# Folding the butterfly stages into the FFN weights in place, with the up and down folds interleaved and the cross-chunk scaling moved to the Scalar engine

A Trainium2 kernel in Tile, reviewed for correctness before it was run.

## The reference

~~~python
import numpy as np
import jax
import jax.numpy as jnp
def _softmax(x, axis=-1):
    return jax.nn.softmax(x, axis=axis)
def _gelu(x):
    return jax.nn.gelu(x, approximate=True)
def _silu(x):
    return jax.nn.silu(x)
def _sigmoid(x):
    return jax.nn.sigmoid(x)
def _layernorm(x, axis=-1, eps=1e-05):
    m = jnp.mean(x, axis=axis, keepdims=True)
    v = jnp.var(x, axis=axis, keepdims=True)
    return (x - m) / jnp.sqrt(v + eps)
def _scatter_add(tgt, idx, src, axis=0):
    return tgt.at[idx].add(src)
def _segment_sum(src, seg, n):
    return jax.ops.segment_sum(src, seg, n)
kernel_name = 'mk_seq_postln_d1_jaxref_r4_9f0d09'
def setup_inputs(seed: int=0):
    np.random.seed(seed)
    _w = jnp.asarray
    def _L0_attn_setup():
        import jax, jax.numpy as jnp
        import numpy as np
        NUM_HEADS = 16
        LORA_SCALE = 32.0 / 8.0
        ROPE_BASE = 10000.0
        def make_sincos(seq_len, dim):
            pos = jnp.arange(seq_len, dtype=jnp.float32)
            i = jnp.arange(0, dim, 2, dtype=jnp.float32) / dim
            theta = pos[:, None] / ROPE_BASE ** i[None, :]
            return (jnp.sin(theta), jnp.cos(theta))
        def apply_rope(x, sin, cos):
            x_even = x[..., 0::2]
            x_odd = x[..., 1::2]
            rot_even = x_even * cos - x_odd * sin
            rot_odd = x_even * sin + x_odd * cos
            return jnp.stack([rot_even, rot_odd], axis=-1).reshape(x.shape)
        key = jax.random.key(seed)
        ks = jax.random.split(key, 9)
        B, T, D, R = (4, 512, 256, 8)
        s = 1.0 / np.sqrt(D)
        return {'query': jax.random.normal(ks[0], (B, T, D), dtype=jnp.float32), 'wq': jax.random.normal(ks[1], (D, D), dtype=jnp.float32) * s, 'wk': jax.random.normal(ks[2], (D, D), dtype=jnp.float32) * s, 'wv': jax.random.normal(ks[3], (D, D), dtype=jnp.float32) * s, 'wo': jax.random.normal(ks[4], (D, D), dtype=jnp.float32) * s, 'Aq': jax.random.normal(ks[5], (D, R), dtype=jnp.float32) * s, 'Bq': jax.random.normal(ks[6], (R, D), dtype=jnp.float32) * 0.01, 'Av': jax.random.normal(ks[7], (D, R), dtype=jnp.float32) * s, 'Bv': jax.random.normal(ks[8], (R, D), dtype=jnp.float32) * 0.01}
    _L0_attn_in = _L0_attn_setup()
    def _L0_ffn_setup():
        import jax, jax.numpy as jnp
        import numpy as np
        D_MODEL = 256
        EXPANSION = 4
        D_HIDDEN = D_MODEL * EXPANSION
        NUM_STAGES = int(np.log2(D_HIDDEN))
        def butterfly(y, weights, dim):
            lead = y.shape[:-1]
            for stage in range(weights.shape[0]):
                s = 2 ** stage
                nb = dim // (2 * s)
                yr = y.reshape(*lead, nb, 2, s)
                a = yr[..., 0, :]
                b = yr[..., 1, :]
                w = weights[stage].reshape(nb, s, 2, 2)
                na = w[..., 0, 0] * a + w[..., 0, 1] * b
                nb2 = w[..., 1, 0] * a + w[..., 1, 1] * b
                y = jnp.stack([na, nb2], axis=-2).reshape(*lead, dim)
            return y
        key = jax.random.key(seed)
        ks = jax.random.split(key, 6)
        B, S = (4, 512)
        x = jax.random.normal(ks[0], (B, S, D_MODEL), jnp.float32)
        W_exp = jax.random.normal(ks[1], (D_MODEL, D_HIDDEN), jnp.float32) * 0.02
        b_exp = jnp.zeros((D_HIDDEN,), jnp.float32)
        up_weights = jax.random.normal(ks[2], (NUM_STAGES, D_HIDDEN // 2, 2, 2), jnp.float32) * 0.02
        up_bias = jnp.zeros((D_HIDDEN,), jnp.float32)
        down_weights = jax.random.normal(ks[3], (NUM_STAGES, D_HIDDEN // 2, 2, 2), jnp.float32) * 0.02
        W_con = jax.random.normal(ks[4], (D_HIDDEN, D_MODEL), jnp.float32) * 0.02
        b_con = jnp.zeros((D_MODEL,), jnp.float32)
        down_bias = jnp.zeros((D_MODEL,), jnp.float32)
        return dict(x=x, W_exp=W_exp, b_exp=b_exp, up_weights=up_weights, up_bias=up_bias, down_weights=down_weights, W_con=W_con, b_con=b_con, down_bias=down_bias)
    _L0_ffn_in = _L0_ffn_setup()
    _d = {'L0_attn_query': _L0_attn_in['query'], 'L0_attn_wq': _L0_attn_in['wq'], 'L0_attn_wk': _L0_attn_in['wk'], 'L0_attn_wv': _L0_attn_in['wv'], 'L0_attn_wo': _L0_attn_in['wo'], 'L0_attn_Aq': _L0_attn_in['Aq'], 'L0_attn_Bq': _L0_attn_in['Bq'], 'L0_attn_Av': _L0_attn_in['Av'], 'L0_attn_Bv': _L0_attn_in['Bv'], 'L0_ffn_W_exp': _L0_ffn_in['W_exp'], 'L0_ffn_b_exp': _L0_ffn_in['b_exp'], 'L0_ffn_up_weights': _L0_ffn_in['up_weights'], 'L0_ffn_up_bias': _L0_ffn_in['up_bias'], 'L0_ffn_down_weights': _L0_ffn_in['down_weights'], 'L0_ffn_W_con': _L0_ffn_in['W_con'], 'L0_ffn_b_con': _L0_ffn_in['b_con'], 'L0_ffn_down_bias': _L0_ffn_in['down_bias']}
    _x0 = _d['L0_attn_query']
    _d['L0_attn_query'] = jax.random.normal(jax.random.fold_in(jax.random.key(seed), 1), (16, 512, 256), dtype=_x0.dtype)
    del _x0
    return _d
def reference(L0_attn_query, L0_attn_wq, L0_attn_wk, L0_attn_wv, L0_attn_wo, L0_attn_Aq, L0_attn_Bq, L0_attn_Av, L0_attn_Bv, L0_ffn_W_exp, L0_ffn_b_exp, L0_ffn_up_weights, L0_ffn_up_bias, L0_ffn_down_weights, L0_ffn_W_con, L0_ffn_b_con, L0_ffn_down_bias):
    def _L0_attn_ref(query, wq, wk, wv, wo, Aq, Bq, Av, Bv):
        import jax, jax.numpy as jnp
        import numpy as np
        NUM_HEADS = 16
        LORA_SCALE = 32.0 / 8.0
        ROPE_BASE = 10000.0
        def make_sincos(seq_len, dim):
            pos = jnp.arange(seq_len, dtype=jnp.float32)
            i = jnp.arange(0, dim, 2, dtype=jnp.float32) / dim
            theta = pos[:, None] / ROPE_BASE ** i[None, :]
            return (jnp.sin(theta), jnp.cos(theta))
        def apply_rope(x, sin, cos):
            x_even = x[..., 0::2]
            x_odd = x[..., 1::2]
            rot_even = x_even * cos - x_odd * sin
            rot_odd = x_even * sin + x_odd * cos
            return jnp.stack([rot_even, rot_odd], axis=-1).reshape(x.shape)
        B, T, D = query.shape
        H = NUM_HEADS
        dh = D // H
        q = query @ wq + query @ Aq @ Bq * LORA_SCALE
        k = query @ wk
        v = query @ wv + query @ Av @ Bv * LORA_SCALE
        def split(x):
            return x.reshape(B, T, H, dh).transpose(0, 2, 1, 3)
        q, k, v = (split(q), split(k), split(v))
        sin, cos = make_sincos(T, dh)
        q = apply_rope(q, sin, cos)
        k = apply_rope(k, sin, cos)
        scores = jnp.einsum('bhqd,bhkd->bhqk', q, k) / jnp.sqrt(jnp.float32(dh))
        causal = jnp.triu(jnp.ones((T, T), dtype=bool), k=1)
        scores = jnp.where(causal[None, None], jnp.float32(-1000000000.0), scores)
        attn = jax.nn.softmax(scores, axis=-1)
        out = jnp.einsum('bhqk,bhkd->bhqd', attn, v)
        out = out.transpose(0, 2, 1, 3).reshape(B, T, D)
        return out @ wo
    def _L0_ffn_ref(x, W_exp, b_exp, up_weights, up_bias, down_weights, W_con, b_con, down_bias):
        import jax, jax.numpy as jnp
        import numpy as np
        D_MODEL = 256
        EXPANSION = 4
        D_HIDDEN = D_MODEL * EXPANSION
        NUM_STAGES = int(np.log2(D_HIDDEN))
        def butterfly(y, weights, dim):
            lead = y.shape[:-1]
            for stage in range(weights.shape[0]):
                s = 2 ** stage
                nb = dim // (2 * s)
                yr = y.reshape(*lead, nb, 2, s)
                a = yr[..., 0, :]
                b = yr[..., 1, :]
                w = weights[stage].reshape(nb, s, 2, 2)
                na = w[..., 0, 0] * a + w[..., 0, 1] * b
                nb2 = w[..., 1, 0] * a + w[..., 1, 1] * b
                y = jnp.stack([na, nb2], axis=-2).reshape(*lead, dim)
            return y
        h = jnp.einsum('bsd,dh->bsh', x, W_exp) + b_exp
        h = butterfly(h, up_weights, D_HIDDEN)
        h = jax.nn.gelu(h + up_bias, approximate=False)
        h = butterfly(h, down_weights, D_HIDDEN)
        y = jnp.einsum('bsh,hd->bsd', h, W_con) + b_con
        return y + down_bias
    x = L0_attn_query
    x = _layernorm(x + _L0_attn_ref(x, L0_attn_wq, L0_attn_wk, L0_attn_wv, L0_attn_wo, L0_attn_Aq, L0_attn_Bq, L0_attn_Av, L0_attn_Bv), axis=-1)
    x = _layernorm(x + _L0_ffn_ref(x, L0_ffn_W_exp, L0_ffn_b_exp, L0_ffn_up_weights, L0_ffn_up_bias, L0_ffn_down_weights, L0_ffn_W_con, L0_ffn_b_con, L0_ffn_down_bias), axis=-1)
    return x
_drawn_inputs = setup_inputs
def setup_inputs(seed=0):
    import zlib
    import numpy as np
    out = dict(_drawn_inputs(seed))
    spreads = {'L0_ffn_b_exp': (0.0, 0.1),
     'L0_ffn_up_bias': (0.0, 0.1),
     'L0_ffn_b_con': (0.0, 0.1),
     'L0_ffn_down_bias': (0.0, 0.1)}
    factors = {'L0_attn_Aq': 3.421, 'L0_attn_Bq': 3.472, 'L0_attn_Av': 3.265, 'L0_attn_Bv': 3.17}
    for name, (base, spread) in spreads.items():
        noise = np.random.default_rng([zlib.crc32(name.encode()), seed]).standard_normal(out[name].shape)
        drawn = base * np.exp(spread * noise) if base else spread * noise
        out[name] = jnp.asarray(drawn.astype(out[name].dtype))
    for name, factor in factors.items():
        out[name] = (out[name] * factor).astype(out[name].dtype)
    return out
~~~

## The kernel before

This version passed the check below.

~~~python
from collections import deque
from contextlib import ExitStack
import numpy as np
import concourse.bass as bass
import concourse.tile as tile
from concourse import mybir
from concourse.masks import make_identity
from concourse._compat import with_exitstack
F32 = mybir.dt.float32
BF16 = mybir.dt.bfloat16
AF = mybir.ActivationFunctionType
ALU = mybir.AluOpType
PSUM = bass.MemoryType.PSUM
P = 128
NH = 16
DH = 16
HG = 32
NG = P // HG
NS = 10
NSP = 7
LN_EPS = 1e-5
MASKED = -float(2**30)
HUGE = 3.0e38
LORA_SCALE = 32.0 / 8.0
QK_SCALE = 1.0 / DH**0.5
BEHIND = 3
@with_exitstack
def decoder_layer(
    ctx: ExitStack,
    tc: tile.TileContext,
    x: bass.AP,
    xT: bass.AP,
    wq: bass.AP,
    wk: bass.AP,
    wv: bass.AP,
    wo: bass.AP,
    lora_in: bass.AP,
    wexpT: bass.AP,
    coef_up: bass.AP,
    coef_dn: bass.AP,
    up_bias: bass.AP,
    wcon: bass.AP,
    b_con: bass.AP,
    down_bias: bass.AP,
    rope: bass.AP,
    stages: bass.AP,
    out: bass.AP,
):
    nc = tc.nc
    B, T, D = x.shape
    NT = T // P
    NC = D // P
    DHID = wcon.shape[0]
    NHC = DHID // P
    DA = D + 1
    NQ = NC * 2
    const = ctx.enter_context(tc.tile_pool(name="const", bufs=1))
    small = ctx.enter_context(tc.tile_pool(name="small", bufs=2))
    ring2 = ctx.enter_context(tc.tile_pool(name="ring2", bufs=2))
    zpool = ctx.enter_context(tc.tile_pool(name="z", bufs=3))
    ppool = ctx.enter_context(tc.tile_pool(name="probs", bufs=3))
    hpool = ctx.enter_context(tc.tile_pool(name="hid", bufs=1))
    ps_w = ctx.enter_context(tc.tile_pool(name="ps_w", bufs=3, space=PSUM))
    ps_a = ctx.enter_context(tc.tile_pool(name="ps_a", bufs=1, space=PSUM))
    ps_b = ctx.enter_context(tc.tile_pool(name="ps_b", bufs=1, space=PSUM))
    ps_pv = ctx.enter_context(tc.tile_pool(name="ps_pv", bufs=1, space=PSUM))
    def bank(name, shape):
        return ps_w.tile(shape, F32, tag="w", name=name)
    wqk = const.tile([P, NC, 2 * D], F32, name="wqk")
    wv_sb = const.tile([P, NC, D], F32, name="wv_sb")
    wo_sb = const.tile([P, NC, D], F32, name="wo_sb")
    rope_sb = const.tile([P, 2, T], F32, name="rope_sb")
    lora = const.tile([8, 4, D], F32, name="lora")
    nc.scalar.dma_start(wqk[:, :, 0:D], wq.rearrange("(c p) e -> p c e", p=P))
    nc.sync.dma_start(lora, lora_in)
    xTs, zs = {}, {}
    def load_xT(b):
        xTs[b] = ring2.tile([P, NC, T], F32, tag="xT", name=f"xT_{b}")
        nc.sync.dma_start(xTs[b], xT[b].rearrange("(c p) t -> p c t", p=P))
    def load_x(b):
        zs[b] = zpool.tile([P, NT, D], F32, tag="z", name=f"z_{b}")
        nc.sync.dma_start(zs[b], x[b].rearrange("(t p) d -> p t d", p=P))
    load_xT(0)
    nc.scalar.dma_start(wqk[:, :, D : 2 * D], wk.rearrange("(c p) e -> p c e", p=P))
    nc.scalar.dma_start(wv_sb, wv.rearrange("(c p) e -> p c e", p=P))
    nc.sync.dma_start(rope_sb, rope)
    early = hpool.tile([P, NHC * T], F32, tag="h", name="early")
    ya = early[:, 0 : NHC * DA].rearrange("p (c d) -> p c d", d=DA)
    stage_bufs = {}
    def load_stages(pair):
        for i in range(2):
            side, c = divmod(2 * pair + i, NHC)
            if pair % 2 == 0:
                buf = small.tile([P, NSP, P], F32, tag="stg", name=f"stg_{side}_{c}")
            else:
                at = NHC * DA + i * NSP * P
                buf = early[:, at : at + NSP * P].rearrange("p (n q) -> p n q", q=P)
            nc.sync.dma_start(buf, stages[:, side, c])
            stage_bufs[side, c] = buf
    load_stages(0)
    nc.scalar.dma_start(ya, wexpT.rearrange("(c p) d -> p c d", p=P))
    load_stages(1)
    coefs = const.tile([P, 2, NS - NSP, NHC, 2], F32, name="coefs")
    ubias = const.tile([P, NHC], F32, name="ubias")
    wdn = const.tile([P, NHC, D], F32, name="wdn")
    bias2 = const.tile([P, 2, D], F32, name="bias2")
    def load_rest():
        nc.sync.dma_start(coefs[:, 0], coef_up)
        nc.sync.dma_start(coefs[:, 1], coef_dn)
        nc.sync.dma_start(ubias, up_bias)
        nc.sync.dma_start(wdn, wcon.rearrange("(c p) d -> p c d", p=P))
        nc.sync.dma_start(wo_sb, wo.rearrange("(c p) e -> p c e", p=P))
        nc.sync.dma_start(bias2[:, 0, :], b_con.partition_broadcast(P))
        nc.sync.dma_start(bias2[:, 1, :], down_bias.partition_broadcast(P))
    yb = const.tile([P, NHC, DA], F32, name="yb")
    wup = yb.rearrange("p c d -> p (c d)")[:, 0 : NC * DHID].rearrange(
        "p (c e) -> p c e", c=NC
    )
    hbias = const.tile([P, NHC], F32, name="hbias")
    causal = const.tile([P, T], F32, name="causal")
    nc.vector.memset(causal, 0.0)
    nc.gpsimd.affine_select(
        out=causal[:, T - P : T],
        in_=causal[:, T - P : T],
        pattern=[[-1, P]],
        compare_op=ALU.is_ge,
        fill=MASKED,
        base=0,
        channel_multiplier=1,
    )
    junk = const.tile([P, T], BF16, name="junk")
    ones_row = const.tile([NG, T], F32, name="ones_row")
    nc.vector.memset(ones_row, 1.0)
    zero_row = const.tile([NG, T], F32, name="zero_row")
    nc.vector.memset(zero_row, 0.0)
    ident = const.tile([P, P], F32, name="ident")
    make_identity(nc, ident)
    power = const.tile([P, NT], F32, name="power")
    nc.gpsimd.memset(power, -0.5)
    for n, w_sb in ((0, wqk), (2, wv_sb)):
        for c in range(NC):
            pl = bank(f"pl_{n}_{c}", [P, D])
            nc.tensor.matmul(
                pl, lora[:, n, c * P : (c + 1) * P], lora[:, n + 1, :], start=True, stop=True
            )
            nc.vector.scalar_tensor_tensor(
                w_sb[:, c, 0:D], pl, LORA_SCALE, w_sb[:, c, 0:D], ALU.mult, ALU.add
            )
    NR = 3
    qz, kz, vaugs, mxs = [], [], [], []
    for r in range(NR):
        qz.append([const.tile([P, 2, T], F32, name=f"qz{r}_{c}") for c in range(NC)])
        kz.append([const.tile([P, 2, T], F32, name=f"kz{r}_{c}") for c in range(NC)])
    for r in range(2):
        vaugs.append(const.tile([P, NT, NH, HG], F32, name=f"vaug{r}"))
    for c in range(NC):
        mxs.append(const.tile([P, NT, P], F32, name=f"mx{c}"))
    def slots(ap, first, count):
        return ap.rearrange("(g i) t -> g i t", i=HG)[:, first : first + count, :]
    def prepare_kz(r, engine):
        for c in range(NC):
            engine.memset(kz[r][c][:, 1, :], 0.0)
            nc.sync.dma_start(
                slots(kz[r][c][:, 1, :], 0, 1), ones_row.rearrange("g (o t) -> g o t", o=1)
            )
    def prepare_mx(c):
        nc.gpsimd.memset(mxs[c], 0.0)
    def prepare_vaug(r):
        nc.gpsimd.memset(vaugs[r][:, :, :, DH:HG], 1.0)
    prepare_kz(0, nc.gpsimd)
    def within_chunk(side, c, y, dst, cols):
        parts = {}
        def begin():
            parts["s"] = stage_bufs[side, c]
            parts["t"] = parts["s"][:, 0, :]
        def multiply(n):
            pb = bank(f"pb_{side}_{c}_{n}", [P, P])
            nc.tensor.matmul(pb, parts["s"][:, n, :], parts["t"], start=True, stop=True)
            t = small.tile([P, P], F32, tag="prod", name=f"prod_{side}_{c}_{n}", bufs=4)
            nc.scalar.copy(t, pb)
            parts["t"] = t
        def apply():
            pb = bank(f"pa_{side}_{c}", [P, cols])
            nc.tensor.matmul(pb, parts["t"], y[:, c, :], start=True, stop=True)
            nc.scalar.copy(dst[:, c, :], pb)
        def idle():
            pass
        yield begin, lambda: multiply(1)
        for n in range(2, NSP):
            yield idle, lambda n=n: multiply(n)
        yield idle, apply
    def in_turn(*tasks):
        return [t for several in zip(*tasks) for t in several]
    def across_chunks(side, s, c, src, dst, cols):
        other = c ^ (1 << (s - NSP))
        parts = {}
        def begin():
            t = small.tile([P, cols], F32, tag="cross", name=f"cross_{side}_{s}_{c}", bufs=3)
            nc.gpsimd.tensor_scalar(
                t, src[:, other, :], coefs[:, side, s - NSP, c, 1:2], None, ALU.mult
            )
            parts["t"] = t
        def rest():
            nc.vector.scalar_tensor_tensor(
                dst[:, c, :], src[:, c, :], coefs[:, side, s - NSP, c, 0:1], parts["t"],
                ALU.mult, ALU.add,
            )
        return begin, rest
    def up_done(d, half):
        pt = bank(f"ptw_{d}_{half}", [P, 4, P])
        for n in range(4):
            nc.tensor.transpose(pt[:, n, :], ya[:, 4 * half + n, d * P : (d + 1) * P], ident)
        nc.vector.tensor_copy(
            wup[:, d, half * 4 * P : (half + 1) * 4 * P],
            pt.rearrange("p n q -> p (n q)"),
        )
    def fold_tasks():
        yd = ya[:, :, 0:D]
        def idle():
            pass
        for c in range(0, NHC, 2):
            yield from in_turn(*(within_chunk(0, i, ya, yb, DA) for i in (c, c + 1)))
            yield idle, lambda c=c: load_stages(c // 2 + 2)
        for s in range(NSP, NS):
            src, dst = (yb, ya) if (s - NSP) % 2 == 0 else (ya, yb)
            for c in range(NHC):
                yield across_chunks(0, s, c, src, dst, DA)
        yield idle, lambda: nc.vector.tensor_add(
            hbias, ya[:, :, D : D + 1].rearrange("p c o -> p (c o)"), ubias
        )
        for d in range(NC):
            for half in range(2):
                yield idle, lambda d=d, half=half: up_done(d, half)
        for n, s in enumerate(range(NS - 1, NSP - 1, -1)):
            src, dst = (wdn, yd) if n % 2 == 0 else (yd, wdn)
            for c in range(NHC):
                yield across_chunks(1, s, c, src, dst, D)
        for c in range(0, NHC, 2):
            yield from in_turn(*(within_chunk(1, i, yd, wdn, D) for i in (c, c + 1)))
            if c < 4:
                yield idle, lambda c=c: load_stages(c // 2 + 6)
        yield idle, lambda: nc.vector.tensor_add(
            bias2[:, 0, :], bias2[:, 0, :], bias2[:, 1, :]
        )
    def project(b, side, c):
        pq = bank(f"pqk_{b}_{side}_{c}", [P, T])
        e = side * D + c * P
        for d in range(NC):
            nc.tensor.matmul(
                pq, wqk[:, d, e : e + P], xTs[b][:, d, :], start=(d == 0), stop=(d == NC - 1)
            )
        own = (qz, kz)[side][b % NR][c][:, 0, :]
        if side == 0:
            nc.vector.tensor_scalar(own, pq, QK_SCALE, None, ALU.mult)
        elif b == 0:
            nc.scalar.copy(own, pq)
        else:
            nc.vector.tensor_copy(own, pq)
        swap = ring2.tile([P, T], F32, tag="swap", name=f"swap_{b}_{side}_{c}", bufs=4)
        for e in range(2):
            nc.sync.dma_start(
                swap.rearrange("(i two) t -> i two t", two=2)[:, e, :],
                own.rearrange("(i two) t -> i two t", two=2)[:, 1 - e, :],
            )
        return swap
    def turn(b, side, c, step):
        swap = state["pr", b, side, c]
        z = (qz, kz)[side][b % NR][c]
        engine = nc.vector if b == 0 and side == 0 else nc.gpsimd
        if step == 0:
            engine.tensor_tensor(z[:, 0, :], z[:, 0, :], rope_sb[:, 0, :], ALU.mult)
            return
        if step == 1:
            engine.tensor_tensor(swap, swap, rope_sb[:, 1, :], ALU.mult)
            return
        engine.tensor_tensor(z[:, 0, :], z[:, 0, :], swap, ALU.add)
        if side == 0:
            nc.sync.dma_start(z[:, 1, :], z[:, 0, :])
            nc.sync.dma_start(
                slots(z[:, 1, :], 0, 1), zero_row.rearrange("g (o t) -> g o t", o=1)
            )
        else:
            for g in range(NG):
                odd = slice(HG * g + DH, HG * (g + 1))
                nc.sync.dma_start(z[odd, 1, :], z[odd, 0, :])
            nc.sync.dma_start(
                slots(z[:, 0, :], DH, 1), ones_row.rearrange("g (o t) -> g o t", o=1)
            )
    def project_v(b, t):
        pv = bank(f"pvv_{b}_{t}", [P, D])
        for d in range(NC):
            nc.tensor.matmul(
                pv,
                xTs[b][:, d, t * P : (t + 1) * P],
                wv_sb[:, d, :],
                start=(d == 0),
                stop=(d == NC - 1),
            )
        nc.scalar.copy(vaugs[b % 2][:, t, :, 0:DH], pv.rearrange("p (h i) -> p h i", i=DH))
    def largest(b, c, par, t, pair, other=0):
        n = (t + 1) * P
        pool, tag = (ps_b, "b") if other else (ps_a, "a")
        ps = pool.tile([P, 2, T], F32, tag=tag, name=f"pm_{b}_{c}_{par}_{t}_{pair}")
        q, k = qz[b % NR][c], kz[b % NR][c]
        mms = []
        for i in range(2):
            g = 2 * pair + i
            rows = slice(HG * g, HG * g + (HG if par else DH))
            mms.append(
                lambda i=i, rows=rows: nc.tensor.matmul(
                    ps[:, i, 0:n],
                    q[rows, par, t * P : n],
                    k[rows, par, 0:n],
                    start=True,
                    stop=True,
                )
            )
        def after():
            for i in range(2):
                g = 2 * pair + i
                col = HG * g + (0 if par else DH)
                nc.vector.tensor_tensor_reduce(
                    out=junk[:, 0:n],
                    in0=ps[:, i, 0:n],
                    in1=causal[:, T - n : T],
                    scale=-1.0,
                    scalar=HUGE,
                    op0=ALU.add,
                    op1=ALU.min,
                    accum_out=mxs[c][:, t, col : col + 1],
                )
        return mms, after
    def place_largest(b, c):
        pt = bank(f"ptm_{b}_{c}", [P, NT, P])
        for t in range(NT):
            nc.tensor.transpose(pt[:, t, :], mxs[c][:, t, :], ident)
        mT = ring2.tile([P, T], F32, tag="mT", name=f"mT_{b}_{c}", bufs=1)
        nc.scalar.copy(mT, pt.rearrange("p t q -> p (t q)"))
        q = qz[b % NR][c]
        nc.sync.dma_start(slots(q[:, 0, :], DH, 1), slots(mT, DH, 1))
        nc.sync.dma_start(slots(q[:, 1, :], 0, 1), slots(mT, 0, 1))
    state = {}
    def weights(b, c, par, k, pair, other=0):
        n = T - k * P
        pool, tag = (ps_a, "a") if other else (ps_b, "b")
        ps = pool.tile([P, 2, T], F32, tag=tag, name=f"pe_{b}_{c}_{par}_{k}_{pair}")
        qt, kt = qz[b % NR][c], kz[b % NR][c]
        if pair == 0:
            state["pT"] = ppool.tile([P, NG, T], F32, tag="pT", name=f"pT_{b}_{c}_{par}_{k}")
        pT = state["pT"]
        mms = []
        for i in range(2):
            g = 2 * pair + i
            rows = slice(HG * g, HG * g + (HG if par else DH + 1))
            mms.append(
                lambda i=i, rows=rows: nc.tensor.matmul(
                    ps[:, i, 0:n],
                    kt[rows, par, k * P : (k + 1) * P],
                    qt[rows, par, k * P : T],
                    start=True,
                    stop=True,
                )
            )
        def after():
            nc.scalar.activation(
                pT[:, 2 * pair : 2 * pair + 2, 0:n], ps[:, :, 0:n], AF.Exp
            )
            nc.gpsimd.affine_select(
                out=pT[:, 2 * pair : 2 * pair + 2, 0:P],
                in_=pT[:, 2 * pair : 2 * pair + 2, 0:P],
                pattern=[[0, 2], [1, P]],
                compare_op=ALU.is_ge,
                fill=0.0,
                base=0,
                channel_multiplier=-1,
            )
        return mms, after, pT
    def weigh(b, c, par, k, pT):
        if k == 0:
            state["po"] = ps_pv.tile([P, T], F32, tag="pv", name=f"po_{b}_{c}_{par}")
        po = state["po"]
        n = T - k * P
        for g in range(NG):
            h = 2 * NG * c + 2 * g + par
            nc.tensor.matmul(
                po[HG * g : HG * (g + 1), k * P : T],
                vaugs[b % 2][:, k, h, :],
                pT[:, g, 0:n],
                start=(k == 0),
                stop=(k == NT - 1),
            )
        if k == NT - 1:
            normalize_heads(b, c, par, po)
    def normalize_heads(b, c, par, po):
        if (c, par) == (0, 0):
            state["o", b] = ring2.tile([P, NT, NH, DH], F32, tag="o", name=f"o_{b}", bufs=1)
        oT = ring2.tile([P, T], F32, tag="oT", name=f"oT_{b}_{c}_{par}")
        nc.scalar.copy(oT, po)
        state["back", b, c, par] = oT
    def turn_back(b, c, par):
        oT = state.pop(("back", b, c, par))
        pt = bank(f"pto_{b}_{c}_{par}", [P, NT, P])
        for t in range(NT):
            nc.tensor.transpose(pt[:, t, :], oT[:, t * P : (t + 1) * P], ident)
        heads = pt.rearrange("p t (g i) -> p t g i", i=HG)
        rec = small.tile([P, NT, NG, 1], F32, tag="rec", name=f"rec_{b}_{c}_{par}")
        nc.vector.reciprocal(rec, heads[:, :, :, DH : DH + 1])
        o = state["o", b].rearrange("p t (c g two) i -> p t c g two i", c=NC, two=2)
        nc.vector.tensor_tensor(
            o[:, :, c, :, par, :],
            heads[:, :, :, 0:DH],
            rec.to_broadcast([P, NT, NG, DH]),
            ALU.mult,
        )
    def turn_heads(b, t):
        of = state["o", b][:, t, :, :].rearrange("p h i -> p (h i)")
        pc = bank(f"ptc_{b}_{t}", [P, NC, P])
        for c in range(NC):
            nc.tensor.transpose(pc[:, c, :], of[:, c * P : (c + 1) * P], ident)
        ocT = small.tile([P, NC, P], F32, tag="ocT", name=f"ocT_{b}_{t}", bufs=3)
        if b + 1 < B:
            nc.scalar.copy(ocT, pc)
        else:
            nc.vector.tensor_copy(ocT, pc)
        state["ocT", b, t] = ocT
    def project_out(b, t):
        ocT = state.pop(("ocT", b, t))
        pw = bank(f"pwo_{b}_{t}", [P, D])
        for c in range(NC):
            nc.tensor.matmul(
                pw, ocT[:, c, :], wo_sb[:, c, :], start=(c == 0), stop=(c == NC - 1)
            )
        z = zs[b]
        nc.vector.tensor_add(z[:, t, :], pw, z[:, t, :])
        stats_of(1, b, t)
    def stats_of(which, b, t):
        if t == 0:
            state["stats", which, b] = small.tile(
                [P, NT, 2], F32, tag=f"stats{which}", name=f"stats{which}_{b}"
            )
        bn = small.tile([P, nc.vector.BN_STATS_DIM], F32, tag="bn", name=f"bn{which}_{b}_{t}")
        nc.vector.bn_stats(bn, zs[b][:, t, :])
        nc.vector.bn_aggr(state["stats", which, b][:, t, :], bn)
    def spread(which, b, t0=0, t1=NT):
        stats = state["stats", which, b]
        if t0 == 0:
            state["norm", which, b] = small.tile(
                [P, 3, NT], F32, tag="norm", name=f"norm{which}_{b}"
            )
        norm = state["norm", which, b]
        ts = slice(t0, t1)
        nc.vector.tensor_scalar(norm[:, 0, ts], stats[:, ts, 1], LN_EPS, None, ALU.add)
        nc.gpsimd.tensor_tensor(norm[:, 1, ts], norm[:, 0, ts], power[:, ts], ALU.pow)
    def centre(which, b, t0=0, t1=NT):
        stats, norm = state["stats", which, b], state["norm", which, b]
        ts = slice(t0, t1)
        nc.vector.scalar_tensor_tensor(
            norm[:, 2, ts], stats[:, ts, 0], -1.0, norm[:, 1, ts], ALU.mult, ALU.mult
        )
        for t in range(t0, t1):
            nc.scalar.activation(
                zs[b][:, t, :],
                zs[b][:, t, :],
                AF.Identity,
                bias=norm[:, 2, t : t + 1],
                scale=norm[:, 1, t : t + 1],
            )
    def turn_x1(b, c):
        if c == 0:
            state["x1T", b] = ring2.tile([P, NC, T], F32, tag="x1T", name=f"x1T_{b}", bufs=1)
        pt = bank(f"pt1_{b}_{c}", [P, NT, P])
        for t in range(NT):
            nc.tensor.transpose(pt[:, t, :], zs[b][:, t, c * P : (c + 1) * P], ident)
        nc.vector.tensor_copy(
            state["x1T", b][:, c, :], pt.rearrange("p t q -> p (t q)")
        )
        if c == NC - 1:
            nc.gpsimd.tensor_tensor(
                zs[b],
                zs[b],
                bias2[:, 0:1, :].to_broadcast([P, NT, D]),
                ALU.add,
            )
    def hidden(b, hc):
        if hc == 0:
            state["h", b] = hpool.tile([P, NHC, T], F32, tag="h", name=f"h_{b}")
        ph = bank(f"ph_{b}_{hc}", [P, T])
        for c in range(NC):
            nc.tensor.matmul(
                ph,
                wup[:, c, hc * P : (hc + 1) * P],
                state["x1T", b][:, c, :],
                start=(c == 0),
                stop=(c == NC - 1),
            )
        h = state["h", b][:, hc, :]
        if b + 1 == B:
            nc.scalar.activation(h, ph, AF.Gelu, bias=hbias[:, hc : hc + 1])
        elif hc % 2 == 0:
            nc.vector.tensor_copy(h, ph)
        else:
            nc.scalar.copy(h, ph)
    def gelus(b):
        h = state["h", b]
        for hc in range(NHC):
            nc.scalar.activation(
                h[:, hc, :], h[:, hc, :], AF.Gelu, bias=hbias[:, hc : hc + 1]
            )
    def contract(b, t, half):
        if half == 0:
            state["py"] = bank(f"py_{b}_{t}", [P, D])
        py = state["py"]
        for hc in range(half * NHC // 2, (half + 1) * NHC // 2):
            nc.tensor.matmul(
                py,
                state["h", b][:, hc, t * P : (t + 1) * P],
                wdn[:, hc, :],
                start=(hc == 0),
                stop=(hc == NHC - 1),
            )
        if half == 1:
            nc.vector.tensor_add(zs[b][:, t, :], py, zs[b][:, t, :])
            stats_of(2, b, t)
    def store(b):
        nc.sync.dma_start(out[b].rearrange("(t p) d -> p t d", p=P), zs[b])
    def finish_tile(b, t):
        spread(2, b, t, t + 1)
        centre(2, b, t, t + 1)
        nc.sync.dma_start(out[b, t * P : (t + 1) * P, :], zs[b][:, t, :])
    per = 2 * NT * NQ
    behind = 2 * NT * BEHIND
    end = B * per + behind
    last = end + 8
    head = 2
    others = {s: [] for s in range(-head, last)}
    holes = {}
    chains = [(c, side) for c in range(NC) for side in range(2)]
    def add(s, f, *args):
        others[s].append(lambda: f(*args))
    def start_projection(b, side, c):
        state["pr", b, side, c] = project(b, side, c)
    for c, side in chains:
        start_projection(0, side, c)
    for c, side in chains:
        for step in range(3):
            add(2 if c and side == 0 else c - head, turn, 0, side, c, step)
    for t in range(NT):
        add(-head + t // 2, project_v, 0, t)
    add(-1, load_rest)
    for r in range(1, NR):
        add(r, prepare_kz, r, nc.gpsimd)
    for i in range(2):
        add(4 + i, prepare_mx, i)
        add(6 + i, prepare_vaug, i)
    for b in range(B):
        s = b * per
        if b > 0:
            for t, at in enumerate((0, 0, 1, 17)):
                add(s + at, project_v, b, t)
        if b + 1 < B:
            add(s, load_xT, b + 1)
            holes.setdefault(s + 10, [])
            for i, (c, side) in enumerate(chains):
                holes[s + 10].append(
                    lambda b=b, side=side, c=c: start_projection(b + 1, side, c)
                )
                for step in range(3):
                    add(s + 11 + 3 * i + step, turn, b + 1, side, c, step)
        add(s + 8, load_x, b)
        add(s + 17, place_largest, b, 0)
        add(s + 33, place_largest, b, 1)
        for n, at in enumerate((35, 43, 54, 59)):
            add(s + at if s + at < end else end + 1, turn_back, b, n // 2, n % 2)
        if b + 1 < B:
            for t in range(NT):
                add(s + (60, 60, 60, 61)[t], turn_heads, b, t)
                add(s + (61, 62, 63, 63)[t], project_out, b, t)
            add(s + 63, spread, 1, b)
            add(s + 64, centre, 1, b)
            for c in range(NC):
                add(s + 66, turn_x1, b, c)
        if b + 2 < B:
            for hc in range(NHC):
                add(s + 67 + hc, hidden, b, hc)
            holes.setdefault(s + 74, []).insert(0, lambda b=b: gelus(b))
            for t in range(NT):
                for half in range(2):
                    at = (76, 78, 80, 82, 84, 88, 89, 90)[2 * t + half]
                    add(s + at, contract, b, t, half)
            add(s + 90, spread, 2, b)
            add(s + 91, centre, 2, b)
            add(s + 91, store, b)
    y, z = B - 2, B - 1
    for hc in range(NHC):
        add(B * per + 3 + 5 * hc // 2, hidden, y, hc)
    add(end + 1, gelus, y)
    for t in range(NT):
        add(end + 2 if t < 3 else end + 3, turn_heads, z, t)
        add(end + 3, project_out, z, t)
    add(end + 3, spread, 1, z)
    add(end + 3, centre, 1, z)
    for t in range(NT):
        for half in range(2):
            add(end + 4, contract, y, t, half)
    add(end + 4, spread, 2, y)
    for c in range(NC):
        add(end + 5, turn_x1, z, c)
    for hc in range(NHC):
        add(end + 5, hidden, z, hc)
    add(end + 6, centre, 2, y)
    add(end + 6, store, y)
    for t in range(NT):
        for half in range(2):
            add(end + 7, contract, z, t, half)
        add(end + 7, finish_tile, z, t)
    fold = list(fold_tasks())
    upto = per * 2
    ahead = 0
    given = 0
    due = deque()
    for s in range(-head, last):
        first, second = [], []
        m, e = s, s - behind
        has_m, has_e = 0 <= m < B * per, 0 <= e < B * per
        for halves in ((0, 1) if has_m != has_e else (0,)):
            if has_m != has_e and s % 2:
                break
            if has_e:
                n, u = divmod(e, 2 * NT)
                b, c, par = n // NQ, n % NQ // 2, n % 2
                k, pair = u // 2, (u + halves) % 2
                mms, after, pT = weights(b, c, par, k, pair, halves)
                first += mms
                second.append(after)
                if pair == 1:
                    due.append((s, (b, c, par, k, pT)))
            if has_m:
                n, u = divmod(m, 2 * NT)
                b, c, par = n // NQ, n % NQ // 2, n % 2
                k, pair = u // 2, (u + halves) % 2
                mms, after = largest(b, c, par, NT - 1 - k, 1 - pair, halves)
                first += mms
                second.append(after)
        for f in first + second:
            f()
        while due and due[0][0] + 2 <= s:
            weigh(*due.popleft()[1])
        for f in others[s]:
            f()
        for f in holes.get(s, ()):
            f()
        to = 5 * (s + head + 1) if s < 0 else 10 + (len(fold) - 10) * (s + 1) // upto
        while given < min(to, len(fold)):
            while ahead < min(given + 3, len(fold)):
                fold[ahead][0]()
                ahead += 1
            fold[given][1]()
            given += 1
def butterfly_coefficients(w, transposed):
    n = 2 * w.shape[1]
    laid = []
    for s in range(NSP, w.shape[0]):
        bit, pair = pairs_of(n, s)
        other = w[s, pair, 1 - bit, bit] if transposed else w[s, pair, bit, 1 - bit]
        laid.append(np.stack([w[s, pair, bit, bit], other], axis=-1))
    laid = np.stack(laid).reshape(-1, n // P, P, 2)
    return np.ascontiguousarray(laid.transpose(2, 0, 1, 3))
def pairs_of(n, s):
    unit = np.arange(n)
    stride = 1 << s
    return (unit >> s) & 1, (unit // (2 * stride)) * stride + unit % stride
def stage_matrices(w, transposed):
    n = 2 * w.shape[1]
    unit = np.arange(n)
    order = range(NSP) if transposed else range(NSP - 1, -1, -1)
    laid = np.zeros((P, n // P, NSP, P), np.float32)
    for place, s in enumerate(order):
        bit, pair = pairs_of(n, s)
        row, chunk = unit % P, unit // P
        partner = row ^ (1 << s)
        straight = transposed if place == 0 else not transposed
        laid[row, chunk, place, row] = w[s, pair, bit, bit]
        if straight:
            laid[row, chunk, place, partner] = w[s, pair, bit, 1 - bit]
        else:
            laid[partner, chunk, place, row] = w[s, pair, bit, 1 - bit]
    return laid
def rope_table(length):
    i = np.arange(0, DH, 2, dtype=np.float32) / np.float32(DH)
    theta = np.arange(length, dtype=np.float32)[:, None] / np.float32(10000.0) ** i[None, :]
    cos, sin = np.cos(theta), np.sin(theta)
    table = np.stack([np.stack([cos, cos], -1), np.stack([-sin, sin], -1)], axis=1)
    table = table.reshape(length, 2, DH).astype(np.float32).transpose(2, 1, 0)
    return np.tile(table, (P // DH, 1, 1))
def kernel(**inputs):
    import concourse.bacc as bacc
    from concourse.bass_utils import run_bass_kernel_spmd
    given = {k: np.asarray(v) for k, v in inputs.items()}
    attn = {k[len("L0_attn_") :]: v for k, v in given.items() if k.startswith("L0_attn_")}
    ffn = {k[len("L0_ffn_") :]: v for k, v in given.items() if k.startswith("L0_ffn_")}
    x = attn["query"]
    feeds = {
        "x": x,
        "xT": x.transpose(0, 2, 1),
        "wq": attn["wq"],
        "wk": attn["wk"],
        "wv": attn["wv"],
        "wo": attn["wo"],
        "lora": np.stack([attn["Aq"].T, attn["Bq"], attn["Av"].T, attn["Bv"]], axis=1),
        "wexpT": np.concatenate([ffn["W_exp"].T, ffn["b_exp"][:, None]], axis=1),
        "coef_up": butterfly_coefficients(ffn["up_weights"], False),
        "coef_dn": butterfly_coefficients(ffn["down_weights"], True),
        "up_bias": ffn["up_bias"].reshape(-1, P).T,
        "wcon": ffn["W_con"],
        "b_con": ffn["b_con"],
        "down_bias": ffn["down_bias"],
        "rope": rope_table(x.shape[1]),
        "stages": np.stack(
            [stage_matrices(ffn["up_weights"], False), stage_matrices(ffn["down_weights"], True)],
            axis=1,
        ),
    }
    nc = bacc.Bacc("TRN2", target_bir_lowering=False, num_devices=1)
    arrays, args = {}, []
    for name, a in feeds.items():
        a = np.ascontiguousarray(a)
        arrays[f"in_{name}"] = a
        args.append(
            nc.dram_tensor(
                f"in_{name}", a.shape, mybir.dt.from_np(a.dtype), kind="ExternalInput"
            ).ap()
        )
    out = nc.dram_tensor("out_y", x.shape, F32, kind="ExternalOutput").ap()
    E = mybir.EngineType
    with tile.TileContext(nc) as tc, tc.manual_schedule(
        engines={E.PE, E.DVE, E.Activation, E.Pool, E.SP}
    ):
        decoder_layer(tc, *args, out)
    r = run_bass_kernel_spmd(nc, [arrays], core_ids=[0])
    return r.results[0]["out_y"]
~~~

## The change

The change folds each butterfly in place in `ya` and `wdn`, so no stage alternates between two buffers any more. The cross-chunk stages run as pairs (`c`, `c | bit`), and their scaling moves from GpSimd to an Identity activation on the Scalar engine. Because the two sides no longer share a buffer, `mixed` spreads the down side's cross-chunk tasks among the up side's within-chunk tasks, then the reverse. `tasks_at` paces the first list up to step `behind` and the second, with weights, up to step `2 * per`.

~~~diff
--- before.py
+++ after.py
@@ -190,59 +190,66 @@
             yield idle, lambda n=n: multiply(n)
         yield idle, apply
     def in_turn(*tasks):
         return [t for several in zip(*tasks) for t in several]
-    def across_chunks(side, s, c, src, dst, cols):
+    def across_chunks(side, s, c, y, cols):
         other = c ^ (1 << (s - NSP))
         parts = {}
         def begin():
             t = small.tile([P, cols], F32, tag="cross", name=f"cross_{side}_{s}_{c}", bufs=3)
-            nc.gpsimd.tensor_scalar(
-                t, src[:, other, :], coefs[:, side, s - NSP, c, 1:2], None, ALU.mult
+            nc.scalar.activation(
+                t, y[:, other, :], AF.Identity, scale=coefs[:, side, s - NSP, c, 1:2]
             )
             parts["t"] = t
         def rest():
             nc.vector.scalar_tensor_tensor(
-                dst[:, c, :], src[:, c, :], coefs[:, side, s - NSP, c, 0:1], parts["t"],
+                y[:, c, :], y[:, c, :], coefs[:, side, s - NSP, c, 0:1], parts["t"],
                 ALU.mult, ALU.add,
             )
         return begin, rest
+    def all_across(side, y, cols):
+        stages = range(NSP, NS) if side == 0 else range(NS - 1, NSP - 1, -1)
+        for s in stages:
+            bit = 1 << (s - NSP)
+            for c in range(NHC):
+                if not c & bit:
+                    yield across_chunks(side, s, c, y, cols)
+                    yield across_chunks(side, s, c | bit, y, cols)
+    def mixed(one, two):
+        one, two = list(one), list(two)
+        keyed = [((i + 0.5) / len(q), n, t) for n, q in enumerate((one, two)) for i, t in enumerate(q)]
+        return [t for _, _, t in sorted(keyed, key=lambda k: k[:2])]
     def up_done(d, half):
         pt = bank(f"ptw_{d}_{half}", [P, 4, P])
         for n in range(4):
             nc.tensor.transpose(pt[:, n, :], ya[:, 4 * half + n, d * P : (d + 1) * P], ident)
         nc.vector.tensor_copy(
             wup[:, d, half * 4 * P : (half + 1) * 4 * P],
             pt.rearrange("p n q -> p (n q)"),
         )
-    def fold_tasks():
-        yd = ya[:, :, 0:D]
-        def idle():
-            pass
-        for c in range(0, NHC, 2):
-            yield from in_turn(*(within_chunk(0, i, ya, yb, DA) for i in (c, c + 1)))
-            yield idle, lambda c=c: load_stages(c // 2 + 2)
-        for s in range(NSP, NS):
-            src, dst = (yb, ya) if (s - NSP) % 2 == 0 else (ya, yb)
-            for c in range(NHC):
-                yield across_chunks(0, s, c, src, dst, DA)
+    def idle():
+        pass
+    def all_within(side, y, cols):
+        for pair in range(NHC // 2):
+            yield from in_turn(
+                *(within_chunk(side, c, y, y, cols) for c in (2 * pair, 2 * pair + 1))
+            )
+            if 4 * side + pair + 2 < NHC:
+                yield idle, lambda n=4 * side + pair + 2: load_stages(n)
+    def fold_end():
+        yield from all_across(0, ya, DA)
         yield idle, lambda: nc.vector.tensor_add(
             hbias, ya[:, :, D : D + 1].rearrange("p c o -> p (c o)"), ubias
         )
         for d in range(NC):
             for half in range(2):
                 yield idle, lambda d=d, half=half: up_done(d, half)
-        for n, s in enumerate(range(NS - 1, NSP - 1, -1)):
-            src, dst = (wdn, yd) if n % 2 == 0 else (yd, wdn)
-            for c in range(NHC):
-                yield across_chunks(1, s, c, src, dst, D)
-        for c in range(0, NHC, 2):
-            yield from in_turn(*(within_chunk(1, i, yd, wdn, D) for i in (c, c + 1)))
-            if c < 4:
-                yield idle, lambda c=c: load_stages(c // 2 + 6)
         yield idle, lambda: nc.vector.tensor_add(
             bias2[:, 0, :], bias2[:, 0, :], bias2[:, 1, :]
         )
+    def fold_tasks():
+        first = mixed(all_within(0, ya, DA), all_across(1, wdn, D))
+        return first, mixed(all_within(1, wdn, D), fold_end())
     def project(b, side, c):
         pq = bank(f"pqk_{b}_{side}_{c}", [P, T])
         e = side * D + c * P
         for d in range(NC):
@@ -612,10 +619,17 @@
     for t in range(NT):
         for half in range(2):
             add(end + 7, contract, z, t, half)
         add(end + 7, finish_tile, z, t)
-    fold = list(fold_tasks())
-    upto = per * 2
+    first, second = fold_tasks()
+    fold = first + second
+    tasks_at = {s: 5 * (s + head + 1) for s in range(-head, 0)}
+    for s in range(behind):
+        tasks_at[s] = 5 * head + (len(first) - 5 * head) * (s + 1) // behind
+    weight = [(5, 3, 4, 1, 3, 1, 2, 1)[s % 8] for s in range(behind, 2 * per)]
+    for s in range(behind, 2 * per):
+        done = sum(weight[: s - behind + 1])
+        tasks_at[s] = len(first) + -(-len(second) * done // sum(weight))
     ahead = 0
     given = 0
     due = deque()
     for s in range(-head, last):
@@ -648,9 +662,9 @@
         for f in others[s]:
             f()
         for f in holes.get(s, ()):
             f()
-        to = 5 * (s + head + 1) if s < 0 else 10 + (len(fold) - 10) * (s + 1) // upto
+        to = tasks_at.get(s, len(fold))
         while given < min(to, len(fold)):
             while ahead < min(given + 3, len(fold)):
                 fold[ahead][0]()
                 ahead += 1
~~~

## The check

The check is the build for the chip, then a run in the instruction-level simulator with its race detector on. The run must end, and the outputs must be finite and agree with the reference within bounds. The ways it can end:

A. it passes
B. a data race: two accesses to the same memory (SBUF, PSUM or DRAM) that nothing orders, a PSUM bank conflict among them
C. a semaphore race: a wait that different increments can meet, or an increment or clear that is not ordered with a wait and can change what the wait sees
D. deadlock or hang: instructions wait on each other for ever, whether the build finds the cycle, the simulator stops, or the run times out
E. NaN or inf turns up in an output or on the way
F. wrong values: finite, but they differ from the reference by more than the check allows
G. a read of memory that was never written or still holds another tile's data, or an access out of bounds
H. the build refuses the kernel: no space, an operand or instruction that the hardware rules do not allow, or a check of the builder such as low-precision accumulation
I. the chip stops the program with an error

## The review, before the run

**Order of loading and first use (least trusted).** `wdn` and `coefs` are filled only in `load_rest`, which is queued by `add(-1, load_rest)`. In the old list the first ten tasks were all within-chunk, so nothing touched those tiles before step -1.

The new first list is `mixed(all_within(0, ya, DA), all_across(1, wdn, D))`, with 4*15 = 60 and 3*8 = 24 tasks. The sort keys are:
- W0 at 0.5/60 = 0.0083
- A0 at 0.5/24 = 0.0208
- W1, W2, W3 at 0.025, 0.042, 0.058
- A1 at 1.5/24 = 0.0625

So A0 has index 1 and A1 has index 5.

`tasks_at[-2]` is 5*(-2+2+1) = 5. At step -2 the loop therefore runs the second halves of tasks 0..4 and the `begin` of tasks 0..6.
- A0's `begin` reads `wdn[:, 4, :]` and `coefs[:, 1, 2, 0, 1:2]` on the Scalar engine.
- A0's `rest` reads and writes `wdn[:, 0, :]` on the Vector engine.
- A1's `begin` reads `wdn[:, 0, :]`.

All of this is emitted one step before the DMAs that fill the two tiles. Tile derives dependencies from emission order, so the loads become writes after these reads and cannot feed them. Both are fresh `const` tiles, so the bytes were never written.

If the run got past this, A1's product would be NaN. Its `rest`, at step -1 after the load, would put NaN in `wdn[:, 4, :]`, and `contract` would carry it to the output. A0's result would be overwritten by the `wdn` DMA.

**In-place pair order (also wrong).** `begin` of `c | bit` must read `y[c]` before `rest` of `c` overwrites it. The window `ahead < min(given + 3, ...)` covers only indices p..p+2.
- In the first list, pairs sit at 1/5, 8/12, 15/19, a distance of 4.
- In the second list (58 and 30 tasks), the first across tasks are at 1, 4, 7, 10, a distance of 3.

In both, the partner in these pairs reads the updated chunk. This would hardly show in values. Each stage scales by about 0.02*sqrt(2), and ten stages give about 3e-16, so the FFN product vanishes beside biases of order 0.1. Finite mistakes in the fold are masked; NaN is not.

**Checked and found safe.**
- `cross`, `bufs=3`: at most three begun tasks are open, and the recycled slot's `rest` has already been emitted.
- `prod`, `bufs=4`: two chunks in turn with two live products each; mixing keeps their relative order.
- `stg` and the `early` regions: `load_stages(n)` follows all readers of the buffers it replaces, and each `stage_bufs` key exists before its `begin`. The extent is 2056 + 1792 = 3848 of 4096.
- Within-chunk in place: `apply` reads `y[:, c, :]` into PSUM and the copy writes back afterwards, a tracked dependency.
- `early` against `h_0`: both use tag `h` with one slot. The fold ends by step 63 and `hidden(0, 0)` is at step 67.
- `wup` in `yb`: written only by `up_done`, 2048 of 2056 columns, and read from step 67.
- `bias2` is summed by step 63 and read at step 66.
- Pacing: 84 tasks by step 23 and 88 more by step 63, so every task is issued.
- `scale=` as a [P,1] pointer: the Trainium skill's "ScalarE: Activation LUTs" allows per-partition scale operands, and `centre` already uses one.
- Semaphores: no manual ones are added.

**Which failure shows first.** The early read of `wdn` and `coefs` is certain from the indices. It may be reported as an unwritten read, as the NaN it yields, or by the builder as a tile with no slot yet.

A 3%, B 2%, C 1%, D 6%, E 24%, F 3%, G 53%, H 7%, I 1%.

Forecast: G

## The result

The version read memory that it had not written, or went out of bounds.

~~~text
RuntimeError: Attempt to read data for sbuf tensor wdn_109 (id: 17) accessed memory that's uninitialized
~~~

## The repair

A later version passed the same check. Against the failing version:

~~~diff
--- before.py
+++ after.py
@@ -36,12 +36,10 @@
     wo: bass.AP,
     lora_in: bass.AP,
     wexpT: bass.AP,
-    coef_up: bass.AP,
-    coef_dn: bass.AP,
+    coef: bass.AP,
     up_bias: bass.AP,
     wcon: bass.AP,
-    b_con: bass.AP,
-    down_bias: bass.AP,
+    biases: bass.AP,
     rope: bass.AP,
     stages: bass.AP,
     out: bass.AP,
@@ -87,7 +85,7 @@
     early = hpool.tile([P, NHC * T], F32, tag="h", name="early")
     ya = early[:, 0 : NHC * DA].rearrange("p (c d) -> p c d", d=DA)
     stage_bufs = {}
-    def load_stages(pair):
+    def load_stages(pair, engine=nc.sync):
         for i in range(2):
             side, c = divmod(2 * pair + i, NHC)
             if pair % 2 == 0:
@@ -95,23 +93,20 @@
             else:
                 at = NHC * DA + i * NSP * P
                 buf = early[:, at : at + NSP * P].rearrange("p (n q) -> p n q", q=P)
-            nc.sync.dma_start(buf, stages[:, side, c])
+            engine.dma_start(buf, stages[:, side, c])
             stage_bufs[side, c] = buf
-    load_stages(0)
+    load_stages(0, nc.scalar)
     nc.scalar.dma_start(ya, wexpT.rearrange("(c p) d -> p c d", p=P))
-    load_stages(1)
     coefs = const.tile([P, 2, NS - NSP, NHC, 2], F32, name="coefs")
     ubias = const.tile([P, NHC], F32, name="ubias")
     wdn = const.tile([P, NHC, D], F32, name="wdn")
     bias2 = const.tile([P, 2, D], F32, name="bias2")
-    def load_rest():
-        nc.sync.dma_start(coefs[:, 0], coef_up)
-        nc.sync.dma_start(coefs[:, 1], coef_dn)
-        nc.sync.dma_start(ubias, up_bias)
-        nc.sync.dma_start(wdn, wcon.rearrange("(c p) d -> p c d", p=P))
-        nc.sync.dma_start(wo_sb, wo.rearrange("(c p) e -> p c e", p=P))
-        nc.sync.dma_start(bias2[:, 0, :], b_con.partition_broadcast(P))
-        nc.sync.dma_start(bias2[:, 1, :], down_bias.partition_broadcast(P))
+    nc.scalar.dma_start(coefs, coef)
+    nc.scalar.dma_start(wdn, wcon.rearrange("(c p) d -> p c d", p=P))
+    load_stages(1, nc.scalar)
+    nc.scalar.dma_start(ubias, up_bias)
+    nc.scalar.dma_start(wo_sb, wo.rearrange("(c p) e -> p c e", p=P))
+    nc.scalar.dma_start(bias2, biases.partition_broadcast(P))
     yb = const.tile([P, NHC, DA], F32, name="yb")
     wup = yb.rearrange("p c d -> p (c d)")[:, 0 : NC * DHID].rearrange(
         "p (c e) -> p c e", c=NC
@@ -129,9 +124,9 @@
         channel_multiplier=1,
     )
     junk = const.tile([P, T], BF16, name="junk")
-    ones_row = const.tile([NG, T], F32, name="ones_row")
+    fixed = const.tile([HG + NG, T], F32, name="fixed")
+    ones_row, zero_row = fixed[0:NG, :], fixed[HG : HG + NG, :]
     nc.vector.memset(ones_row, 1.0)
-    zero_row = const.tile([NG, T], F32, name="zero_row")
     nc.vector.memset(zero_row, 0.0)
     ident = const.tile([P, P], F32, name="ident")
     make_identity(nc, ident)
@@ -192,28 +187,28 @@
     def in_turn(*tasks):
         return [t for several in zip(*tasks) for t in several]
     def across_chunks(side, s, c, y, cols):
-        other = c ^ (1 << (s - NSP))
+        pair = (c, c ^ (1 << (s - NSP)))
         parts = {}
         def begin():
-            t = small.tile([P, cols], F32, tag="cross", name=f"cross_{side}_{s}_{c}", bufs=3)
-            nc.scalar.activation(
-                t, y[:, other, :], AF.Identity, scale=coefs[:, side, s - NSP, c, 1:2]
-            )
-            parts["t"] = t
+            for one, other in (pair, pair[::-1]):
+                t = small.tile([P, cols], F32, tag="cross", name=f"x_{side}_{s}_{one}", bufs=4)
+                nc.scalar.activation(
+                    t, y[:, other, :], AF.Identity, scale=coefs[:, side, s - NSP, one, 1:2]
+                )
+                parts[one] = t
         def rest():
-            nc.vector.scalar_tensor_tensor(
-                y[:, c, :], y[:, c, :], coefs[:, side, s - NSP, c, 0:1], parts["t"],
-                ALU.mult, ALU.add,
-            )
+            for one in pair:
+                nc.vector.scalar_tensor_tensor(
+                    y[:, one, :], y[:, one, :], coefs[:, side, s - NSP, one, 0:1], parts[one],
+                    ALU.mult, ALU.add,
+                )
         return begin, rest
     def all_across(side, y, cols):
         stages = range(NSP, NS) if side == 0 else range(NS - 1, NSP - 1, -1)
         for s in stages:
-            bit = 1 << (s - NSP)
             for c in range(NHC):
-                if not c & bit:
+                if not c & (1 << (s - NSP)):
                     yield across_chunks(side, s, c, y, cols)
-                    yield across_chunks(side, s, c | bit, y, cols)
     def mixed(one, two):
         one, two = list(one), list(two)
         keyed = [((i + 0.5) / len(q), n, t) for n, q in enumerate((one, two)) for i, t in enumerate(q)]
@@ -553,7 +548,6 @@
             add(2 if c and side == 0 else c - head, turn, 0, side, c, step)
     for t in range(NT):
         add(-head + t // 2, project_v, 0, t)
-    add(-1, load_rest)
     for r in range(1, NR):
         add(r, prepare_kz, r, nc.gpsimd)
     for i in range(2):
@@ -722,12 +716,16 @@
         "wo": attn["wo"],
         "lora": np.stack([attn["Aq"].T, attn["Bq"], attn["Av"].T, attn["Bv"]], axis=1),
         "wexpT": np.concatenate([ffn["W_exp"].T, ffn["b_exp"][:, None]], axis=1),
-        "coef_up": butterfly_coefficients(ffn["up_weights"], False),
-        "coef_dn": butterfly_coefficients(ffn["down_weights"], True),
+        "coef": np.stack(
+            [
+                butterfly_coefficients(ffn["up_weights"], False),
+                butterfly_coefficients(ffn["down_weights"], True),
+            ],
+            axis=1,
+        ),
         "up_bias": ffn["up_bias"].reshape(-1, P).T,
         "wcon": ffn["W_con"],
-        "b_con": ffn["b_con"],
-        "down_bias": ffn["down_bias"],
+        "biases": np.stack([ffn["b_con"], ffn["down_bias"]]),
         "rope": rope_table(x.shape[1]),
         "stages": np.stack(
             [stage_matrices(ffn["up_weights"], False), stage_matrices(ffn["down_weights"], True)],
~~~

## Which parts matter

Each of these was run through the same check:

- only the part of the repair at lines 132 to 207 (from `ones_row = const.tile([NG, T], F32, name="ones_row")`) of the failing version: read memory that it had not written, or went out of bounds, as before
- only the part of the repair at lines 212 to 216 (from `bit = 1 << (s - NSP)`) of the failing version: read memory that it had not written, or went out of bounds, as before
- the repair without its part at lines 132 to 207 (from `ones_row = const.tile([NG, T], F32, name="ones_row")`) of the failing version: passed the check
- the repair without its part at lines 212 to 216 (from `bit = 1 << (s - NSP)`) of the failing version: passed the check

## Why

**The fault.** `wdn` and `coefs` are filled only inside `load_rest`, and the call is queued by `add(-1, load_rest)`. The change made both tiles needed at step -2, one step before that call, and left that line alone.

`fold_tasks` now starts with `mixed(all_within(0, ya, DA), all_across(1, wdn, D))`. The two lists hold 60 and 24 tasks. Their first keys are 0.5/60 = 0.0083 and 0.5/24 = 0.0208, and the second within-chunk task has key 0.025. Task 1 of the merged list is therefore `across_chunks(1, 9, 0, wdn, D)`.

At `s = -2`, `tasks_at[-2]` is 5*(-2+2+1) = 5. With `given` at 0, the window `ahead < min(given + 3, len(fold))` issues the `begin` of tasks 0, 1 and 2. Task 1's `begin` reads `y[:, other, :]`, which is `wdn[:, 4, :]` since 0 ^ 4 = 4, scaled by a column of `coefs`.

`load_rest` runs at `s = -1`, later in code order. The DMA into `wdn` can only be ordered after that read, never before it. The simulator therefore meets bytes of `wdn` that nothing has written, and says so. The other reads of `wdn` at that step come later: task 1's `rest` needs the product of this `begin`, and task 5's `begin` reads the chunk 0 that this `rest` writes.

In the version before, the down side's cross-chunk tasks came after the whole up side. The first ten tasks, those due by the end of step -1, were all within-chunk.

**What removes it.** The repair drops `load_rest` and its queueing line. It issues `nc.scalar.dma_start(coefs, coef)` and `nc.scalar.dma_start(wdn, ...)` right after the tiles are declared, ahead of the schedule loop. Every fold task then follows its loads in code order. This cures the fault rather than hiding it.

**What does not.** The part at lines 132 to 207 (the `fixed` tile and the paired `across_chunks`) failed as before when applied alone, and the repair passed without it. The part at lines 212 to 216 behaved the same way. Neither is needed for this message. By reading, the stacked `coef` and `biases` inputs and the choice of DMA queue are not needed either. No run isolates them.

**A second fault, which the check would probably miss.** In place, the partner's `begin` must read chunk `c` before the `rest` of `c` overwrites it. Tasks 1 and 5 are a pair, but the window reaches only two tasks ahead, so the partner reads the updated chunk. The repair cures this by issuing both products in one `begin` and both updates in one `rest`.

No run had this order with the loads in place, but the part runs show that the check misses wrong cross-chunk folds. Without lines 132 to 207, only chunks with the bit clear are updated. Without lines 212 to 216, each pair is updated twice. Both passed. Weights near 0.02 shrink the folded matrices by a factor of about 3e-16 over ten stages, and of about 1e-11 over the seven within-chunk stages alone, so the FFN product is far below the biases.

**Smallest repair, not run.** `add(-head, load_rest)` would emit the loads at step -2, where `others[s]` runs before the fold tasks. It would leave the pair order wrong.

**Not settled.** The load hunks were not run alone. `coefs` was unwritten at the same instruction, and the run does not show why `wdn` was the tile named.

## On a chip

By the code it would do harm: the first cross-chunk products would come from whatever bytes `wdn` and `coefs` held, and task 5's `rest`, emitted after the load, would add such a product into `wdn[:, 4, :]`. Whether the output shows it depends on those bytes, and nothing shown says what SBUF holds at the start of a kernel.

## The review in hindsight

The review named the cause and the letter. The deciding step was to compute the sort keys of `mixed`, find "A0 has index 1", and set that against `tasks_at[-2]` = 5 and `add(-1, load_rest)`. That placed the read of `wdn[:, 4, :]` one step ahead of its load with no guess about timing.

It also found the in-place pair order and said that this "would hardly show in values". The part runs support that: two versions with other plainly wrong cross-chunk folds passed. Keeping that finding out of the forecast avoided letter F. The other checks (`cross`, `stg`, `early`, `bias2`) are not contradicted by any run. No real flaw is visible.

## What to carry to other kernels

When work is interleaved or moved earlier in a hand-paced schedule, list every tile that the moved tasks read and find the step at which its load is emitted; a load issued later in code order cannot feed an earlier read. Work out the first few merged indices and the first pacing values, including any look-ahead window. A passing comparison does not show that a part is right if the inputs shrink its contribution to nothing: here two versions with wrong folds passed.
